# A change to a kernel

A Trainium2 kernel in raw Bass. Each change is traced through the code before it is run; then its result is given, and at the end why.

## The inputs

From the reference program:

~~~python
kernel_name = 'mk_adj_resnorm_d2_adj_128_bf9c23'
~~~

The reference program's inputs, by name, type and shape:

~~~text
x: float32 [8192, 128]
adj: float32 [8192, 8192]
L0_gnn_kernel: float32 [128, 128]
L0_gnn_bias: float32 [128]
L0_gnn_beta: float32 [8192]
L1_gnn_edge_index: int32 [2, 100]
L1_gnn_L: float32 [2, 2]
L1_gnn_mass: float32 [8192]
L1_gnn_evals0: float32 [64]
L1_gnn_evals1: float32 [128]
L1_gnn_diffusion_time: float32 [2, 128]
~~~

## The kernel

This version passes the check below. Parts that the changes do not touch are left out, as marked.

~~~python
from contextlib import ExitStack
import concourse.bass as bass
from concourse import mybir
F32 = mybir.dt.float32
F32R = mybir.dt.float32r
ALU = mybir.AluOpType
ACT = mybir.ActivationFunctionType
AX = mybir.AxisListType
P = 128
N = 8192
F = 128
W = 512
TILES = N // P
BLOCKS = N // W
SUB = W // P
CHUNK = SUB * W
HALF = CHUNK // 2
RAW = 8
SPLIT = 4
LEAD = 3
HELD = 3
EPS = 1e-5
BODY = [("A", c) for c in range(HELD)]
# ... lines 24 to 27 left out
LAST_BODY = list(BODY)
BODY += [("T", t) for t in range(LEAD)]
L = len(BODY)
assert L == 2 * BLOCKS and BODY.index(("T", BLOCKS - HELD)) + RAW == L and L % RAW == 0
GAP_HEAD = RAW - HELD - LEAD
GAP_LAST = L - len(LAST_BODY)
HEAD = BLOCKS + GAP_HEAD + LEAD
PASSES = BLOCKS - 2
LAST = HEAD + PASSES * L
TAIL = LAST + L
FINAL = TAIL + BLOCKS
ITEMS = [("T", t) for t in range(BLOCKS)] + [None] * GAP_HEAD + [("T", t) for t in range(LEAD)]
ITEMS += BODY * PASSES + LAST_BODY + [None] * GAP_LAST
ITEMS += [("A", c) for c in range(BLOCKS)] + [("Z", g) for g in range(BLOCKS * BLOCKS)]
def is_loaded(n):
    return ITEMS[n] is not None and not (ITEMS[n][0] == "A" and ITEMS[n][1] < HELD)
def is_turned(item):
    return item[0] == "T" and item[1] >= BLOCKS - HELD
LOADS = [sum(is_loaded(n) for n in range(at % RAW, at + 1, RAW)) for at in range(len(ITEMS))]
STEPS = [0]
for item in ITEMS:
    STEPS.append(STEPS[-1] + (item is not None and item[0] == "T"))
STEPS = STEPS[1:]
def missing_after(n):
    count = 0
    while n + 1 + count < len(ITEMS) and ITEMS[n + 1 + count] is None:
        count += 1
    return count
def build(nc, adj_t, adj_n, x_tiles, x_blocks, beta_mass, gnn_kernel, bias, evals0, evals1, times, x1_store, out):
    with ExitStack() as ctx:
        def sb(name, shape, dt=F32):
            return ctx.enter_context(nc.sbuf_tensor(name, shape, dt))
        def pb(name, shape):
            return ctx.enter_context(nc.psum_tensor(name, shape, F32))
        def sem(name):
            return ctx.enter_context(nc.semaphore(name))
        raw = sb("raw", [P, RAW, CHUNK])
        hi = sb("hi", [P, SPLIT, HALF], F32R)
        lo = sb("lo", [P, SPLIT, HALF], F32R)
        w_hi = sb("w_hi", [P, TILES * F], F32R)
        w_lo = sb("w_lo", [P, TILES * F], F32R)
        spec = sb("spec", [P, N])
        y_hi = sb("y_hi", [P, W], F32R)
        y_lo = sb("y_lo", [P, W], F32R)
        xi = sb("xi", [P, W])
        work = sb("work", [P, W])
        rows = sb("rows", [P, W])
        rows_end = sb("rows_end", [P, W])
        rows_held = sb("rows_held", [P, SUB, P // 2])
        k_sb = sb("k_sb", [P, F])
        bias_sb = sb("bias_sb", [P, F])
        ident = sb("ident", [P, P])
        ones = sb("ones", [P, 1])
# ... lines 81 to 85 left out
        deg_held = sb("deg_held", [P, SUB])
# ... lines 87 to 90 left out
        var = sb("var", [P, SUB])
        root = sb("root", [P, SUB])
        quot = sb("quot", [P, SUB])
        rstd = sb("rstd", [P, SUB])
# ... lines 95 to 99 left out
        turned = pb("turned", [P, 4, W])
        kout = pb("kout", [P, W])
        degp = turned[:, 3, 0:SUB]
        acc_end = [acc, kout]
        s_raw = [sem(f"s_raw{i}") for i in range(RAW)]
        s_hi = sem("s_hi")
        s_lo = sem("s_lo")
        s_half = sem("s_half")
        s_rows = sem("s_rows")
        s_x = [sem(f"s_quarter{i}") for i in range(4)]
        s_whi = sem("s_whi")
        s_wlo = sem("s_wlo")
        s_zero = sem("s_zero")
        s_share = sem("s_share")
        s_fold = sem("s_fold")
        s_turn = sem("s_turn")
        s_evals = sem("s_evals")
        s_const = sem("s_const")
# ... lines 118 to 123 left out
        s_agg = sem("s_agg")
        s_aggc = sem("s_aggc")
        s_kout = sem("s_kout")
# ... lines 127 to 129 left out
        s_y = sem("s_y")
# ... lines 131 to 140 left out
        s_fin = sem("s_fin")
        s_out = sem("s_out")
        CONSTS = 3
        CHAIN = 15
        CHAIN_END = 9
        FEATURES_AT, BEGIN_AT = len(LAST_BODY) - 2, L - 1
        TURN_AT, SUM_AT, ROOT_AT, OUT_AT = 3, 6, 8, 11
        Z_TURN, Z_SPLIT = 3, 6
        out_blocks = out.rearrange("(b k p) f -> b p k f", k=SUB, p=P)
        block = ctx.enter_context(nc.Block())
        def landed(eng, q, m):
            per_pass = 0 if isinstance(m, int) else LOADS[q + L] - LOADS[q]
            eng.wait_ge(s_raw[q % RAW], m * (16 * per_pass) + 16 * LOADS[q])
        def halves(q, m, h):
            return m * (2 * L) + 2 * q + h + 1
        def turns(q, m, h):
            count = sum(item is not None and is_turned(item) for item in ITEMS[:q])
            return m * (2 * HELD) + 2 * count + h + 1
        def step_for(q, h):
            return 1 + (2 * missing_after(q) if h else 0)
        @block.sync
        def _(sp):
            def load(src, index, q, m):
                n = q if isinstance(m, int) else q + L
                before = n - RAW
                while before >= 0 and ITEMS[before] is None:
                    before -= RAW
                if before >= 0 and ITEMS[before][0] == "T":
                    count = SUB * STEPS[before]
                    sp.wait_ge(s_rows, count if isinstance(m, int) else m * (SUB * BLOCKS) + count - SUB * BLOCKS)
                elif before >= 0:
                    count = 2 * before + 2
                    sp.wait_ge(s_lo, count if isinstance(m, int) else m * (2 * L) + count - 2 * L)
                sp.dma_start(raw[:, q % RAW, :], src[bass.ds(index, 1), :, :].rearrange("a p n -> p (a n)"))\
                  .then_inc(s_raw[q % RAW], 16)
            def load_step(t, block_at, q, m):
                if t < BLOCKS - HELD:
                    load(adj_t, block_at + t + HELD, q, m)
                else:
                    load(adj_n, block_at + t + HELD - BLOCKS, q, m)
            for n in range(HEAD):
                if n < 4:
                    quarter = slice(n * N // 4, (n + 1) * N // 4)
                    sp.dma_start(spec[:, quarter], x_tiles[:, quarter]).then_inc(s_x[n], 16)
                if ITEMS[n] is not None:
                    load_step(ITEMS[n][1], BLOCKS * (n >= BLOCKS), n, 0)
            def one_pass(order, q0, m, block_at):
                for q, (kind, t) in enumerate(order):
                    if kind == "A":
                        if t >= HELD:
                            load(adj_n, block_at + t, q0 + q, m)
                    else:
                        load_step(t, block_at + (BLOCKS if t >= LEAD else 2 * BLOCKS), q0 + q, m)
            one_pass(BODY, HEAD, 0, 0)
            with sp.Fori(1, PASSES) as m:
                one_pass(BODY, HEAD, m, m * BLOCKS)
            one_pass(LAST_BODY, LAST, 0, PASSES * BLOCKS)
            for c in range(HELD, BLOCKS):
                load(adj_n, (BLOCKS - 1) * BLOCKS + c, TAIL + c, 0)
            def final(q0, m, first):
                for g in range(BLOCKS):
                    load(adj_t, m * (2 * BLOCKS) + first + g, q0 + g, m)
            final(FINAL, 0, 0)
            with sp.Fori(0, (BLOCKS - 2) // 2) as m:
                final(FINAL + BLOCKS, m, BLOCKS)
                final(FINAL + 2 * BLOCKS, m, 2 * BLOCKS)
            final(FINAL + (BLOCKS - 1) * BLOCKS, 0, (BLOCKS - 1) * BLOCKS)
            sp.wait_ge(s_out, 16 * BLOCKS)
            sp.wait_ge(s_x1, 16 * BLOCKS)
        @block.gpsimd
        def _(pool):
            nc.gpsimd.memset(ones[:, :], 1.0).then_inc(s_ones, 1)
            nc.gpsimd.memset(ident[:, :], 0.0).then_inc(s_ident, 1)
            pool.wait_ge(s_ident, 1)
            nc.gpsimd.affine_select(out=ident[:, :], in_=ident[:, :], compare_op=ALU.not_equal, fill=1.0,
                                    base=0, pattern=[[-1, P]], channel_multiplier=1).then_inc(s_ident, 1)
            def add_rows(t, q, m, s):
                if is_turned(("T", t)):
                    landed(pool, q, m)
                else:
                    pool.wait_ge(s_lo, halves(q, m, 1))
                before = m * (SUB * BLOCKS) + SUB * (STEPS[q] - 1)
                head = isinstance(m, int) and m + s == 0
                held = is_turned(("T", t))
                if held:
                    tile = raw[:, q % RAW, :].rearrange("p (k c f) -> p c k f", k=SUB, f=P)
                    total = rows[:, :].rearrange("p (k f) -> p k f", f=P)
                    first, last = t == BLOCKS - HELD, t == BLOCKS - 1
                else:
                    tile = raw[:, q % RAW, :].rearrange("p (k w) -> p k w", w=W)
                    total = rows[:, :]
                    first, last = t == 0, t == BLOCKS - HELD - 1
                for k in range(SUB):
                    if first and k == 0:
                        continue
                    if first and k == 1:
                        if q > 0:
                            pool.wait_ge(s_rows, before)
                        if t == 0 and not head:
                            pool.wait_ge(s_fold, m + s)
                        nc.gpsimd.tensor_tensor(total, tile[:, 0], tile[:, 1], ALU.add).then_inc(s_rows, 2)
                        continue
                    pool.wait_ge(s_rows, before + k)
                    target = total
                    if last and not held and k == SUB - 1:
                        target = rows_end[:, :]
                        if not head:
                            pool.wait_ge(s_kout, m + s)
                    if head and not held and k == SUB - 1:
                        pool.wait_ge(s_share, t + 1)
                        if last:
                            nc.gpsimd.tensor_tensor(target, total, rows_end[:, :], ALU.add).then_inc(s_rows, 1)
                        else:
                            pool.sem_inc(s_rows, 1)
                        continue
                    nc.gpsimd.tensor_tensor(target, total, tile[:, k], ALU.add).then_inc(s_rows, 1)
                if held and last:
                    pool.wait_ge(s_rows, before + SUB)
                    if not head:
                        pool.wait_ge(s_y, m + s)
                    nc.gpsimd.tensor_tensor(rows_held[:, :, :], total[:, :, 0:P // 2], total[:, :, P // 2:P],
                                            ALU.add).then_inc(s_fold, 1)
            for n in range(HEAD):
                if ITEMS[n] is not None:
                    add_rows(ITEMS[n][1], n, 0, n // BLOCKS)
            def one_pass(order, q0, m, s):
                for q, (kind, t) in enumerate(order):
                    if kind == "T":
                        add_rows(t, q0 + q, m, s + (0 if t >= LEAD else 1))
            with pool.Fori(0, PASSES) as m:
                one_pass(BODY, HEAD, m, 1)
            one_pass(LAST_BODY, LAST, 0, BLOCKS - 1)
            pool.wait_ge(s_exp, 2)
            pool.wait_ge(s_fold, BLOCKS)
            for c in range(BLOCKS):
                if c:
                    pool.wait_ge(s_coef, c * (SUB + 1))
                for k in range(SUB):
                    nc.gpsimd.tensor_scalar(rows[:, k * P:(k + 1) * P], e1, e0[:, c * SUB + k:c * SUB + k + 1],
                                            None, ALU.mult).then_inc(s_coef, 1)
                pool.wait_ge(s_coef, c * (SUB + 1) + SUB)
                pool.wait_ge(s_added, (BLOCKS - 1) * BLOCKS + c + 1)
                nc.gpsimd.tensor_tensor(spec[:, c * W:(c + 1) * W], rows[:, :], spec[:, c * W:(c + 1) * W],
                                        ALU.mult).then_inc(s_coef, 1)
        @block.scalar
        def _(act):
            act.dma_start(k_sb[:, :], gnn_kernel).then_inc(s_const, 16)
            act.dma_start(bias_sb[:, :], bias.partition_broadcast(P)).then_inc(s_const, 16)
            act.dma_start(t_sb[:, :], times).then_inc(s_const, 16)
            def split(q, m, item):
                turn = is_turned(item)
                if not turn:
                    landed(act, q, m)
                for h in range(2):
                    if not (isinstance(m, int) and 2 * q + h < SPLIT):
                        act.wait_ge(s_half, halves(q, m, h) - SPLIT)
                    if turn:
                        act.wait_ge(s_turn, turns(q, m, h))
                        src = turned[:, 2 * h:2 * h + 2, :].rearrange("p a w -> p (a w)")
                    else:
                        src = raw[:, q % RAW, h * HALF:(h + 1) * HALF]
                    nc.scalar.activation(hi[:, (2 * q + h) % SPLIT, :], src, ACT.Copy).then_inc(s_hi, step_for(q, h))
            def load_block(m, s):
                if not (isinstance(m, int) and s + m == 0):
                    act.wait_ge(s_y, m + s)
                act.dma_start(xi[:, :], x_blocks[bass.ds(m + s, 1), :, :].rearrange("a p n -> p (a n)"))\
                   .then_inc(s_xi, 16)
                act.dma_start(bm[:, :], beta_mass[bass.ds(m + s, 1), :, :].rearrange("a p n -> p (a n)"))\
                   .then_inc(s_xi, 16)
            def diag(m, s):
                act.wait_ge(s_xi, m * 32 + 32 * (s + 1))
                if not (isinstance(m, int) and s + m == 0):
                    act.wait_ge(s_x1, m * 16 + 16 * s)
                for k in range(SUB):
                    nc.scalar.activation(work[:, k * P:(k + 1) * P], ident[:, :], ACT.Copy,
                                         scale=bm[:, k:k + 1]).then_inc(s_diag, 1)
            def copy_agg(m, s, bank):
                act.wait_ge(s_agg, m + s + 1)
                nc.scalar.activation(work[:, :], bank, ACT.Copy).then_inc(s_aggc, 1)
            def take_root(m, nth):
                act.wait_ge(s_var, m + nth + 1)
                nc.scalar.activation(root[:, :], var[:, :], ACT.Sqrt).then_inc(s_root, 1)
            def store_x1(m, s):
                act.wait_ge(s_y, m + s + 1)
                act.dma_start(x1_store[bass.ds(m + s, 1), :, :].rearrange("a p n -> p (a n)"), work[:, :])\
                   .then_inc(s_x1, 16)
            load_block(0, 0)
            for n in range(HEAD):
                if n < 4:
                    quarter = slice(n * N // 4, (n + 1) * N // 4)
                    act.wait_ge(s_x[n], 16)
                    nc.scalar.activation(w_hi[:, quarter], spec[:, quarter], ACT.Copy).then_inc(s_whi, 1)
                if ITEMS[n] is not None:
                    split(n, 0, ITEMS[n])
                if n == 4:
                    act.wait_ge(s_ident, 2)
                    diag(0, 0)
                if n == HEAD - 2:
                    copy_agg(0, 0, part[:, 0, :])
            take_root(0, 0)
            def one_pass(order, q0, m, s):
                for q, item in enumerate(order):
                    split(q0 + q, m, item)
                    if q == 4:
                        store_x1(m, s)
                        load_block(m, s + 1)
                    if q == 10:
                        diag(m, s + 1)
                    if q == FEATURES_AT + 1:
                        copy_agg(m, s + 1, acc[:, :])
                take_root(m, s + 1)
            with act.Fori(0, PASSES) as m:
                one_pass(BODY, HEAD, m, 0)
            one_pass(LAST_BODY, LAST, 0, PASSES)
            def split_z(c):
                act.wait_ge(s_zt, c + 1)
                nc.scalar.activation(w_hi[:, c * W:(c + 1) * W], turned[:, c % 2, :], ACT.Copy).then_inc(s_zhi, 1)
            for e in range(2 * BLOCKS):
                split(TAIL + e, 0, ITEMS[TAIL + e])
# ... lines 360 to 370 left out
            def finish(g, m, j, b):
# ... lines 372 to 386 left out
                if g == BLOCKS - 1:
                    act.wait_ge(s_out, m * 32 + 16 * (j + 1))
            def final(q0, m, j, b):
                for g in range(BLOCKS):
                    split(q0 + g, m, ("Z", g))
                    finish(g, m, j, b)
# ... lines 393 to 399 left out
        def _(dve):
            chain = [0]
            def link(ins, base):
                chain[0] += 1
                ins.then_inc(s_dve, 1)
                dve.wait_ge(s_dve, base + chain[0])
            def split(q, m, item):
                for h in range(2):
                    dve.wait_ge(s_hi, halves(q, m, h))
                    if is_turned(item):
                        src = turned[:, 2 * h:2 * h + 2, :].rearrange("p a w -> p (a w)")
                    else:
                        src = raw[:, q % RAW, h * HALF:(h + 1) * HALF]
                    nc.vector.tensor_tensor(lo[:, (2 * q + h) % SPLIT, :], src,
                                            hi[:, (2 * q + h) % SPLIT, :].bitcast(F32), ALU.subtract)\
                      .then_inc(s_lo, step_for(q, h))
            def add_part(m, s, c, q):
                dve.wait_ge(s_half, halves(q, m, 1))
                if c > 0:
                    dve.wait_ge(s_added, m * BLOCKS + s * BLOCKS + c)
                here = spec[:, (c % BLOCKS) * W:(c % BLOCKS + 1) * W]
                nc.vector.tensor_tensor(here, part[:, c % 2, :], here, ALU.add).then_inc(s_added, 1)
            def statistics(src, base):
                for k in range(SUB):
                    ins = nc.vector.bn_stats(stats[:, k, :], src[:, k * F:(k + 1) * F])
                link(ins, base)
                nc.vector.tensor_tensor(mean[:, :], stats[:, :, 1], stats[:, :, 4], ALU.add)
                nc.vector.tensor_tensor(gap[:, :], stats[:, :, 1], stats[:, :, 4], ALU.subtract)
                link(nc.vector.tensor_tensor(var[:, :], stats[:, :, 2], stats[:, :, 5], ALU.add), base)
                nc.vector.tensor_scalar(mean[:, :], mean[:, :], 0.5, None, ALU.mult)
                nc.vector.tensor_scalar(var[:, :], var[:, :], 1.0 / F, EPS, ALU.mult, ALU.add)
                link(nc.vector.scalar_tensor_tensor(out=quot[:, :], in0=gap[:, :], scalar=0.25, in1=gap[:, :],
                                                    op0=ALU.mult, op1=ALU.mult), base)
                nc.vector.tensor_tensor(var[:, :], var[:, :], quot[:, :], ALU.add).then_inc(s_var, 1)
            def reciprocal_root(m, nth, base):
                dve.wait_ge(s_root, m + nth + 1)
                link(nc.vector.reciprocal(rstd[:, :], root[:, :]), base)
                link(nc.vector.tensor_tensor(quot[:, :], var[:, :], rstd[:, :], ALU.mult), base)
                link(nc.vector.tensor_tensor(quot[:, :], quot[:, :], root[:, :], ALU.add), base)
                link(nc.vector.tensor_scalar(quot[:, :], quot[:, :], 0.5, None, ALU.mult), base)
                link(nc.vector.reciprocal(rstd[:, :], quot[:, :]), base)
            def centre(dst, src, k):
                return nc.vector.tensor_scalar(dst[:, k * F:(k + 1) * F], src[:, k * F:(k + 1) * F],
                                               mean[:, k:k + 1], rstd[:, k:k + 1], ALU.subtract, ALU.mult)
            def layer0(m, s):
                chain[0] = 0
                base = m * CHAIN + s * CHAIN
                dve.wait_ge(s_kout, m + s + 1)
                dve.wait_ge(s_xi, m * 32 + 32 * (s + 1))
                dve.wait_ge(s_fold, m + s + 1)
                nc.vector.tensor_reduce(deg_held[:, :], rows_held[:, :, :], AX.X, ALU.add)
                link(nc.vector.tensor_tensor(deg[:, :], degp, bm[:, 0:SUB], ALU.add), base)
                link(nc.vector.tensor_tensor(deg[:, :], deg[:, :], deg_held[:, :], ALU.add), base)
                link(nc.vector.reciprocal(inv[:, :], deg[:, :]), base)
                for k in range(SUB):
                    cols = slice(k * F, (k + 1) * F)
                    ins = nc.vector.scalar_tensor_tensor(out=work[:, cols], in0=kout[:, cols], scalar=inv[:, k:k + 1],
                                                         in1=xi[:, cols], op0=ALU.mult, op1=ALU.add)
                link(ins, base)
                for k in range(SUB):
                    cols = slice(k * F, (k + 1) * F)
                    ins = nc.vector.tensor_tensor(work[:, cols], work[:, cols], bias_sb[:, :], ALU.add)
                link(ins, base)
                statistics(work, base)
            def layer0_end(m, s):
                base = m * CHAIN + s * CHAIN
                reciprocal_root(m, s, base)
                for k in range(SUB):
                    ins = centre(work, work, k)
                link(ins, base)
                for k in range(SUB):
                    cols = slice(k * F, (k + 1) * F)
                    ins = nc.vector.tensor_scalar(y_hi[:, cols], work[:, cols], bm[:, SUB + k:SUB + k + 1],
                                                  None, ALU.mult)
                link(ins, base)
                for k in range(SUB):
                    cols = slice(k * F, (k + 1) * F)
                    ins = nc.vector.scalar_tensor_tensor(out=y_lo[:, cols], in0=work[:, cols],
                                                         scalar=bm[:, SUB + k:SUB + k + 1],
                                                         in1=y_hi[:, cols].bitcast(F32),
                                                         op0=ALU.mult, op1=ALU.subtract)
                ins.then_inc(s_y, 1)
                assert chain[0] == CHAIN
            dve.wait_ge(s_const, 16 * CONSTS)
            nc.vector.tensor_scalar(t_sb[:, :], t_sb[:, :], -1.0, None, ALU.mult).then_inc(s_negt, 1)
            for n in range(HEAD):
                if n < 4:
                    quarter = slice(n * N // 4, (n + 1) * N // 4)
                    dve.wait_ge(s_whi, n + 1)
                    nc.vector.tensor_tensor(w_lo[:, quarter], spec[:, quarter], w_hi[:, quarter].bitcast(F32),
                                            ALU.subtract).then_inc(s_wlo, 1)
                if ITEMS[n] is not None:
                    split(n, 0, ITEMS[n])
                if n < BLOCKS - HELD:
                    tile = raw[:, n % RAW, (SUB - 1) * W:SUB * W]
                    if n == 0:
                        nc.vector.tensor_copy(rows_end[:, :], tile).then_inc(s_share, 1)
                    else:
                        dve.wait_ge(s_share, n)
                        nc.vector.tensor_tensor(rows_end[:, :], rows_end[:, :], tile, ALU.add).then_inc(s_share, 1)
                if n == BLOCKS - 1:
                    dve.wait_ge(s_wlo, 4)
                    nc.vector.memset(spec[:, :], 0.0).then_inc(s_zero, 1)
            layer0(0, 0)
            layer0_end(0, 0)
            dve.wait_ge(s_zero, 1)
            def one_pass(order, q0, m, s):
                for q, item in enumerate(order):
                    if q == BEGIN_AT:
                        layer0(m, s + 1)
                    split(q0 + q, m, item)
                    if q >= 2 and order[q - 2][0] == "A":
                        add_part(m, s, order[q - 2][1], q0 + q - 2)
                for q in range(len(order) - 2, len(order)):
                    if order[q][0] == "A":
                        add_part(m, s, order[q][1], q0 + q)
                if len(order) <= BEGIN_AT:
                    layer0(m, s + 1)
                layer0_end(m, s + 1)
# ... lines 519 to 521 left out
            for e in range(2 * BLOCKS):
# ... lines 523 to 525 left out
                if 0 <= e - Z_SPLIT < BLOCKS:
                    c = e - Z_SPLIT
                    dve.wait_ge(s_zhi, c + 1)
                    nc.vector.tensor_tensor(w_lo[:, c * W:(c + 1) * W], turned[:, c % 2, :],
                                            w_hi[:, c * W:(c + 1) * W].bitcast(F32), ALU.subtract).then_inc(s_zlo, 1)
            def finish(g, m, j, b):
                base = BLOCKS * CHAIN + m * (2 * CHAIN_END) + j * CHAIN_END
# ... lines 533 to 538 left out
                if g == ROOT_AT:
                    reciprocal_root(m * 2, BLOCKS + j, base)
                    for k in range(SUB):
                        ins = centre(fin[:, b, :], x1_in[:, b, :], k)
                    ins.then_inc(s_fin, 1)
                    assert chain[0] == CHAIN_END
            def final(q0, m, j, b):
                for g in range(BLOCKS):
                    split(q0 + g, m, ("Z", g))
                    finish(g, m, j, b)
# ... lines 549 to 555 left out
        def _(pe):
            def multiply(dst, left_hi, left_lo, first_tile, q, m, start, stop, ahead=None):
                for h in range(2):
                    at = (2 * q + h) % SPLIT
                    pe.wait_ge(s_hi, halves(q, m, h))
                    for k in range(2):
                        cols = slice((first_tile + 2 * h + k) * P, (first_tile + 2 * h + k + 1) * P)
                        moving = hi[:, at, k * W:(k + 1) * W]
                        nc.tensor.matmul(dst, left_hi[:, cols], moving, start=(start and h == 0 and k == 0), stop=False)
                        nc.tensor.matmul(dst, left_lo[:, cols], moving, start=False, stop=False)
                    pe.wait_ge(s_lo, halves(q, m, h))
                    for k in range(2):
                        cols = slice((first_tile + 2 * h + k) * P, (first_tile + 2 * h + k + 1) * P)
                        ins = nc.tensor.matmul(dst, left_hi[:, cols], lo[:, at, k * W:(k + 1) * W],
                                               start=False, stop=(stop and h == 1 and k == 1))
                    ins.then_inc(s_half, step_for(q, h))
                    if ahead is not None and is_turned(ahead):
                        turn_half(ahead, q + 2, m, h)
            def turn_half(item, q, m, h):
                landed(pe, q, m)
                if item[1] > BLOCKS - HELD:
                    pe.wait_ge(s_lo, halves(q - 1, m, h))
                for k in range(2):
                    for b in range(SUB):
                        at = b * W + (2 * h + k) * P
                        turn = nc.tensor.transpose(turned[:, 2 * h + k, b * P:(b + 1) * P],
                                                   raw[:, q % RAW, at:at + P], ident[:, :])
                turn.then_inc(s_turn, 1)
            def first_product(t, q, m, s, bank, ahead=None):
                if t == 0 and not (isinstance(m, int) and m + s < 2):
                    pe.wait_ge(s_aggc, m + s)
                multiply(bank, w_hi, w_lo, SUB * ((t + HELD) % BLOCKS), q, m, t == 0, False, ahead)
                if t == BLOCKS - 1:
                    pe.wait_ge(s_diag, m * SUB + SUB * (s + 1))
                    for k in range(SUB):
                        cols = slice(k * P, (k + 1) * P)
                        ins = nc.tensor.matmul(bank[:, cols], xi[:, cols], work[:, cols],
                                               start=False, stop=(k == SUB - 1))
                    ins.then_inc(s_agg, 1)
            def feature_product(m, s):
                pe.wait_ge(s_aggc, m + s + 1)
                pe.wait_ge(s_rows, m * (SUB * BLOCKS) + SUB * BLOCKS * (s + 1))
                for k in range(SUB):
                    cols = slice(k * P, (k + 1) * P)
                    nc.tensor.matmul(kout[:, k * F:(k + 1) * F], work[:, cols], k_sb[:, :], start=True, stop=True)
                for k in range(SUB):
                    ins = nc.tensor.matmul(turned[:, 3, k:k + 1], rows_end[:, k * P:(k + 1) * P], ones[:, :],
                                           start=True, stop=True)
                ins.then_inc(s_kout, 1)
            def second_product(c, q, m, s, ahead=None):
                if c == 0:
                    pe.wait_ge(s_y, m + s + 1)
                if c >= 2:
                    pe.wait_ge(s_added, m * BLOCKS + s * BLOCKS + c - 1)
                multiply(part[:, c % 2, :], y_hi, y_lo, 0, q, m, True, True, ahead)
            pe.wait_ge(s_const, 16 * CONSTS)
            pe.wait_ge(s_ones, 1)
            pe.wait_ge(s_ident, 2)
            for n in range(HEAD):
                if ITEMS[n] is None:
                    continue
                t = ITEMS[n][1]
                if n < BLOCKS:
                    pe.wait_ge(s_wlo, max(u + HELD for u in range(n + 1) if u < BLOCKS - HELD) // 4 + 1)
                    first_product(t, n, 0, 0, part[:, 0, :], ITEMS[n + 2] if n + 2 < BLOCKS else None)
                else:
                    first_product(t, n, 0, 1, acc[:, :])
                    if t == 0:
                        feature_product(0, 0)
            def one_pass(order, q0, m, s):
                for q, (kind, t) in enumerate(order):
                    ahead = order[q + 2] if q + 2 < len(order) else None
                    if kind == "A":
                        second_product(t, q0 + q, m, s, ahead)
                    elif t >= LEAD:
                        first_product(t, q0 + q, m, s + 1, acc[:, :], ahead)
                    else:
                        first_product(t, q0 + q, m, s + 2, acc[:, :], ahead)
                    if q == FEATURES_AT:
                        feature_product(m, s + 1)
# ... lines 636 to 654 left out
            def finish(g, m, j, b):
                if g == TURN_AT:
                    pe.wait_ge(s_res, m * 2 + j + 1)
                    for k in range(SUB):
                        cols = slice(k * P, (k + 1) * P)
                        turn = nc.tensor.transpose(turned[:, 2 + b, cols], res_t[:, b, cols], ident[:, :])
                    turn.then_inc(s_rt, 1)
            def final(q0, m, j, b):
                for g in range(BLOCKS):
                    multiply(acc_end[1 - b][:, :], w_hi, w_lo, SUB * g, q0 + g, m, g == 0, g == BLOCKS - 1)
                    finish(g, m, j, b)
# ... lines 666 to 670 left out
def kernel(**inputs):
# ... lines 672 to 691 left out
    args = [nc.dram_tensor(name, a.shape, F32, kind="ExternalInput").ap() for name, a in arrays.items()]
    args.append(nc.dram_tensor("x1_store", (BLOCKS, P, SUB * F), F32).ap())
    args.append(nc.dram_tensor("out", (N, F), F32, kind="ExternalOutput").ap())
# ... lines 695 to 698 left out
~~~

## The check

Each version is built for the chip and then run in the instruction-level simulator with its race detector on. The run must end, and the outputs must be finite and agree with the reference within bounds. A version can fail by a data race, a semaphore race, a deadlock, NaN or inf, wrong values, a read of memory that it has not written, or a refusal by the build. The simulator fills memory that was never written with NaN and refuses most reads of bytes that still belong to an earlier tile.

## Change 1, to the kernel above

~~~diff
--- before.py
+++ after.py
@@ -44,10 +44,17 @@
 def is_turned(item):
     return item[0] == "T" and item[1] >= BLOCKS - HELD
 LOADS = [sum(is_loaded(n) for n in range(at % RAW, at + 1, RAW)) for at in range(len(ITEMS))]
-STEPS = [0]
-for item in ITEMS:
-    STEPS.append(STEPS[-1] + (item is not None and item[0] == "T"))
-STEPS = STEPS[1:]
+def running(marks):
+    counts, count = [], 0
+    for mark in marks:
+        count += bool(mark)
+        counts.append(count)
+    return counts
+STEPS = running(item is not None and item[0] == "T" and not is_turned(item) for item in ITEMS)
+GPSIMD_LOW = {("A", c) for c in (1, 3, 13, 14, 15)}
+BY_GPSIMD = [h == 1 and n < TAIL and ITEMS[n] in GPSIMD_LOW for n in range(len(ITEMS)) for h in range(2)]
+LOW_GPSIMD = running(BY_GPSIMD)
+LOW_VECTOR = running(ITEMS[u // 2] is not None and not BY_GPSIMD[u] for u in range(len(BY_GPSIMD)))
 def missing_after(n):
     count = 0
     while n + 1 + count < len(ITEMS) and ITEMS[n + 1 + count] is None:
@@ -71,9 +78,9 @@
         y_lo = sb("y_lo", [P, W], F32R)
         xi = sb("xi", [P, W])
         work = sb("work", [P, W])
-        rows = sb("rows", [P, W])
-        rows_end = sb("rows_end", [P, W])
-        rows_held = sb("rows_held", [P, SUB, P // 2])
+        rows = sb("rows", [P, 2 * W])
+        held_sums = sb("held_sums", [P, SUB, HELD])
+        unused = sb("unused", [P, W], mybir.dt.bfloat16)
         k_sb = sb("k_sb", [P, F])
         bias_sb = sb("bias_sb", [P, F])
         ident = sb("ident", [P, P])
@@ -104,6 +111,7 @@
         s_raw = [sem(f"s_raw{i}") for i in range(RAW)]
         s_hi = sem("s_hi")
         s_lo = sem("s_lo")
+        s_lo_pool = sem("s_lo_pool")
         s_half = sem("s_half")
         s_rows = sem("s_rows")
         s_x = [sem(f"s_quarter{i}") for i in range(4)]
@@ -111,7 +119,8 @@
         s_wlo = sem("s_wlo")
         s_zero = sem("s_zero")
         s_share = sem("s_share")
-        s_fold = sem("s_fold")
+        s_held = sem("s_held")
+        s_xb = sem("s_xb")
         s_turn = sem("s_turn")
         s_evals = sem("s_evals")
         s_const = sem("s_const")
@@ -141,9 +150,10 @@
         s_fin = sem("s_fin")
         s_out = sem("s_out")
         CONSTS = 3
-        CHAIN = 15
-        CHAIN_END = 9
-        FEATURES_AT, BEGIN_AT = len(LAST_BODY) - 2, L - 1
+        CHAIN = 13
+        CHAIN_END = 8
+        FEATURES_AT, BEGIN_AT = len(LAST_BODY) - 2, L - 2
+        BIAS_AT = FEATURES_AT
         TURN_AT, SUM_AT, ROOT_AT, OUT_AT = 3, 6, 8, 11
         Z_TURN, Z_SPLIT = 3, 6
         out_blocks = out.rearrange("(b k p) f -> b p k f", k=SUB, p=P)
@@ -156,21 +166,31 @@
         def turns(q, m, h):
             count = sum(item is not None and is_turned(item) for item in ITEMS[:q])
             return m * (2 * HELD) + 2 * count + h + 1
+        def wait_low(eng, q, m, h):
+            u = 2 * q + h
+            done, counts = (s_lo_pool, LOW_GPSIMD) if BY_GPSIMD[u] else (s_lo, LOW_VECTOR)
+            per_pass = 0 if isinstance(m, int) else counts[u + 2 * L] - counts[u]
+            eng.wait_ge(done, m * per_pass + counts[u])
         def step_for(q, h):
             return 1 + (2 * missing_after(q) if h else 0)
         @block.sync
         def _(sp):
             def load(src, index, q, m):
-                n = q if isinstance(m, int) else q + L
-                before = n - RAW
+                in_loop = not isinstance(m, int)
+                before = (q + L if in_loop else q) - RAW
                 while before >= 0 and ITEMS[before] is None:
                     before -= RAW
-                if before >= 0 and ITEMS[before][0] == "T":
-                    count = SUB * STEPS[before]
-                    sp.wait_ge(s_rows, count if isinstance(m, int) else m * (SUB * BLOCKS) + count - SUB * BLOCKS)
-                elif before >= 0:
-                    count = 2 * before + 2
-                    sp.wait_ge(s_lo, count if isinstance(m, int) else m * (2 * L) + count - 2 * L)
+                if before >= 0:
+                    u = 2 * before + 1
+                    if ITEMS[before][0] == "T":
+                        done, count, per_pass = s_rows, 2 * STEPS[before], 2 * (BLOCKS - HELD)
+                    elif BY_GPSIMD[u]:
+                        done, count, per_pass = s_lo_pool, LOW_GPSIMD[u], len(GPSIMD_LOW)
+                    elif before < TAIL:
+                        done, count, per_pass = s_lo, LOW_VECTOR[u], 2 * L - len(GPSIMD_LOW)
+                    else:
+                        done, count, per_pass = s_lo, LOW_VECTOR[u], 2 * L
+                    sp.wait_ge(done, m * per_pass + count - per_pass if in_loop else count)
                 sp.dma_start(raw[:, q % RAW, :], src[bass.ds(index, 1), :, :].rearrange("a p n -> p (a n)"))\
                   .then_inc(s_raw[q % RAW], 16)
             def load_step(t, block_at, q, m):
@@ -215,63 +235,54 @@
             nc.gpsimd.affine_select(out=ident[:, :], in_=ident[:, :], compare_op=ALU.not_equal, fill=1.0,
                                     base=0, pattern=[[-1, P]], channel_multiplier=1).then_inc(s_ident, 1)
             def add_rows(t, q, m, s):
-                if is_turned(("T", t)):
-                    landed(pool, q, m)
+                wait_low(pool, q, m, 1)
+                before = m * (2 * (BLOCKS - HELD)) + 2 * (STEPS[q] - 1)
+                head = isinstance(m, int) and m + s == 0
+                first, second = raw[:, q % RAW, 0:HALF], raw[:, q % RAW, HALF:CHUNK]
+                if t == 0:
+                    if not head:
+                        pool.wait_ge(s_kout, m + s)
+                    nc.gpsimd.tensor_tensor(rows[:, :], first, second, ALU.add).then_inc(s_rows, 2)
+                    return
+                pool.wait_ge(s_rows, before)
+                nc.gpsimd.tensor_tensor(rows[:, :], rows[:, :], first, ALU.add).then_inc(s_rows, 1)
+                pool.wait_ge(s_rows, before + 1)
+                if head:
+                    pool.wait_ge(s_share, t)
+                    nc.gpsimd.tensor_tensor(rows[:, 0:W], rows[:, 0:W], second[:, 0:W], ALU.add).then_inc(s_rows, 1)
                 else:
-                    pool.wait_ge(s_lo, halves(q, m, 1))
-                before = m * (SUB * BLOCKS) + SUB * (STEPS[q] - 1)
-                head = isinstance(m, int) and m + s == 0
-                held = is_turned(("T", t))
-                if held:
-                    tile = raw[:, q % RAW, :].rearrange("p (k c f) -> p c k f", k=SUB, f=P)
-                    total = rows[:, :].rearrange("p (k f) -> p k f", f=P)
-                    first, last = t == BLOCKS - HELD, t == BLOCKS - 1
-                else:
-                    tile = raw[:, q % RAW, :].rearrange("p (k w) -> p k w", w=W)
-                    total = rows[:, :]
-                    first, last = t == 0, t == BLOCKS - HELD - 1
-                for k in range(SUB):
-                    if first and k == 0:
-                        continue
-                    if first and k == 1:
-                        if q > 0:
-                            pool.wait_ge(s_rows, before)
-                        if t == 0 and not head:
-                            pool.wait_ge(s_fold, m + s)
-                        nc.gpsimd.tensor_tensor(total, tile[:, 0], tile[:, 1], ALU.add).then_inc(s_rows, 2)
-                        continue
-                    pool.wait_ge(s_rows, before + k)
-                    target = total
-                    if last and not held and k == SUB - 1:
-                        target = rows_end[:, :]
-                        if not head:
-                            pool.wait_ge(s_kout, m + s)
-                    if head and not held and k == SUB - 1:
-                        pool.wait_ge(s_share, t + 1)
-                        if last:
-                            nc.gpsimd.tensor_tensor(target, total, rows_end[:, :], ALU.add).then_inc(s_rows, 1)
-                        else:
-                            pool.sem_inc(s_rows, 1)
-                        continue
-                    nc.gpsimd.tensor_tensor(target, total, tile[:, k], ALU.add).then_inc(s_rows, 1)
-                if held and last:
-                    pool.wait_ge(s_rows, before + SUB)
-                    if not head:
-                        pool.wait_ge(s_y, m + s)
-                    nc.gpsimd.tensor_tensor(rows_held[:, :, :], total[:, :, 0:P // 2], total[:, :, P // 2:P],
-                                            ALU.add).then_inc(s_fold, 1)
+                    nc.gpsimd.tensor_tensor(rows[:, :], rows[:, :], second, ALU.add).then_inc(s_rows, 1)
+            def low(q, m):
+                pool.wait_ge(s_hi, halves(q, m, 1))
+                wait_low(pool, q, m, 0)
+                u = 2 * q + 1
+                nc.gpsimd.tensor_tensor(lo[:, u % SPLIT, :], raw[:, q % RAW, HALF:CHUNK],
+                                        hi[:, u % SPLIT, :].bitcast(F32), ALU.subtract).then_inc(s_lo_pool, 1)
+            def add_bias(m, s):
+                pool.wait_ge(s_agg, m + s + 1)
+                nc.gpsimd.tensor_tensor(xi[:, :].rearrange("p (k f) -> p k f", f=F),
+                                        xi[:, :].rearrange("p (k f) -> p k f", f=F),
+                                        bias_sb[:, :].unsqueeze(1).to_broadcast([P, SUB, F]), ALU.add).then_inc(s_xb, 1)
+            pool.wait_ge(s_const, 16 * CONSTS)
             for n in range(HEAD):
-                if ITEMS[n] is not None:
+                if ITEMS[n] is not None and not is_turned(ITEMS[n]):
                     add_rows(ITEMS[n][1], n, 0, n // BLOCKS)
+                if n == BLOCKS:
+                    add_bias(0, 0)
             def one_pass(order, q0, m, s):
-                for q, (kind, t) in enumerate(order):
-                    if kind == "T":
+                for q, item in enumerate(order):
+                    kind, t = item
+                    if kind == "T" and not is_turned(item):
                         add_rows(t, q0 + q, m, s + (0 if t >= LEAD else 1))
+                    if item in GPSIMD_LOW:
+                        low(q0 + q, m)
+                    if q == BIAS_AT:
+                        add_bias(m, s)
             with pool.Fori(0, PASSES) as m:
                 one_pass(BODY, HEAD, m, 1)
             one_pass(LAST_BODY, LAST, 0, BLOCKS - 1)
             pool.wait_ge(s_exp, 2)
-            pool.wait_ge(s_fold, BLOCKS)
+            pool.wait_ge(s_y, BLOCKS)
             for c in range(BLOCKS):
                 if c:
                     pool.wait_ge(s_coef, c * (SUB + 1))
@@ -280,7 +291,7 @@
                                             None, ALU.mult).then_inc(s_coef, 1)
                 pool.wait_ge(s_coef, c * (SUB + 1) + SUB)
                 pool.wait_ge(s_added, (BLOCKS - 1) * BLOCKS + c + 1)
-                nc.gpsimd.tensor_tensor(spec[:, c * W:(c + 1) * W], rows[:, :], spec[:, c * W:(c + 1) * W],
+                nc.gpsimd.tensor_tensor(spec[:, c * W:(c + 1) * W], rows[:, 0:W], spec[:, c * W:(c + 1) * W],
                                         ALU.mult).then_inc(s_coef, 1)
         @block.scalar
         def _(act):
@@ -300,6 +311,19 @@
                     else:
                         src = raw[:, q % RAW, h * HALF:(h + 1) * HALF]
                     nc.scalar.activation(hi[:, (2 * q + h) % SPLIT, :], src, ACT.Copy).then_inc(s_hi, step_for(q, h))
+                    if sums:
+                        held_row_sum(m, *sums.pop(0))
+                if turn:
+                    sums.extend((q, item[1] - BLOCKS + HELD, k) for k in range(SUB))
+                    if len(sums) == SUB:
+                        held_row_sum(m, *sums.pop(0))
+            sums = []
+            def held_row_sum(m, q, i, k):
+                before = SUB * sum(item is not None and is_turned(item) for item in ITEMS[:q]) + k
+                if before > 0:
+                    act.wait_ge(s_held, m * (SUB * HELD) + before)
+                nc.scalar.activation(unused[:, :], raw[:, q % RAW, k * W:(k + 1) * W], ACT.Copy,
+                                     accum_out=held_sums[:, k, i:i + 1]).then_inc(s_held, 1)
             def load_block(m, s):
                 if not (isinstance(m, int) and s + m == 0):
                     act.wait_ge(s_y, m + s)
@@ -337,6 +361,8 @@
                     diag(0, 0)
                 if n == HEAD - 2:
                     copy_agg(0, 0, part[:, 0, :])
+            while sums:
+                held_row_sum(0, *sums.pop(0))
             take_root(0, 0)
             def one_pass(order, q0, m, s):
                 for q, item in enumerate(order):
@@ -348,6 +374,8 @@
                         diag(m, s + 1)
                     if q == FEATURES_AT + 1:
                         copy_agg(m, s + 1, acc[:, :])
+                while sums:
+                    held_row_sum(m, *sums.pop(0))
                 take_root(m, s + 1)
             with act.Fori(0, PASSES) as m:
                 one_pass(BODY, HEAD, m, 0)
@@ -405,6 +433,8 @@
                 dve.wait_ge(s_dve, base + chain[0])
             def split(q, m, item):
                 for h in range(2):
+                    if BY_GPSIMD[2 * q + h]:
+                        continue
                     dve.wait_ge(s_hi, halves(q, m, h))
                     if is_turned(item):
                         src = turned[:, 2 * h:2 * h + 2, :].rearrange("p a w -> p (a w)")
@@ -412,7 +442,7 @@
                         src = raw[:, q % RAW, h * HALF:(h + 1) * HALF]
                     nc.vector.tensor_tensor(lo[:, (2 * q + h) % SPLIT, :], src,
                                             hi[:, (2 * q + h) % SPLIT, :].bitcast(F32), ALU.subtract)\
-                      .then_inc(s_lo, step_for(q, h))
+                      .then_inc(s_lo, 1)
             def add_part(m, s, c, q):
                 dve.wait_ge(s_half, halves(q, m, 1))
                 if c > 0:
@@ -434,9 +464,10 @@
             def reciprocal_root(m, nth, base):
                 dve.wait_ge(s_root, m + nth + 1)
                 link(nc.vector.reciprocal(rstd[:, :], root[:, :]), base)
-                link(nc.vector.tensor_tensor(quot[:, :], var[:, :], rstd[:, :], ALU.mult), base)
-                link(nc.vector.tensor_tensor(quot[:, :], quot[:, :], root[:, :], ALU.add), base)
-                link(nc.vector.tensor_scalar(quot[:, :], quot[:, :], 0.5, None, ALU.mult), base)
+                link(nc.vector.scalar_tensor_tensor(out=quot[:, :], in0=var[:, :], scalar=0.5, in1=rstd[:, :],
+                                                    op0=ALU.mult, op1=ALU.mult), base)
+                link(nc.vector.scalar_tensor_tensor(out=quot[:, :], in0=root[:, :], scalar=0.5, in1=quot[:, :],
+                                                    op0=ALU.mult, op1=ALU.add), base)
                 link(nc.vector.reciprocal(rstd[:, :], quot[:, :]), base)
             def centre(dst, src, k):
                 return nc.vector.tensor_scalar(dst[:, k * F:(k + 1) * F], src[:, k * F:(k + 1) * F],
@@ -446,8 +477,9 @@
                 base = m * CHAIN + s * CHAIN
                 dve.wait_ge(s_kout, m + s + 1)
                 dve.wait_ge(s_xi, m * 32 + 32 * (s + 1))
-                dve.wait_ge(s_fold, m + s + 1)
-                nc.vector.tensor_reduce(deg_held[:, :], rows_held[:, :, :], AX.X, ALU.add)
+                dve.wait_ge(s_held, m * (SUB * HELD) + SUB * HELD * (s + 1))
+                dve.wait_ge(s_xb, m + s + 1)
+                nc.vector.tensor_reduce(deg_held[:, :], held_sums[:, :, :], AX.X, ALU.add)
                 link(nc.vector.tensor_tensor(deg[:, :], degp, bm[:, 0:SUB], ALU.add), base)
                 link(nc.vector.tensor_tensor(deg[:, :], deg[:, :], deg_held[:, :], ALU.add), base)
                 link(nc.vector.reciprocal(inv[:, :], deg[:, :]), base)
@@ -455,10 +487,6 @@
                     cols = slice(k * F, (k + 1) * F)
                     ins = nc.vector.scalar_tensor_tensor(out=work[:, cols], in0=kout[:, cols], scalar=inv[:, k:k + 1],
                                                          in1=xi[:, cols], op0=ALU.mult, op1=ALU.add)
-                link(ins, base)
-                for k in range(SUB):
-                    cols = slice(k * F, (k + 1) * F)
-                    ins = nc.vector.tensor_tensor(work[:, cols], work[:, cols], bias_sb[:, :], ALU.add)
                 link(ins, base)
                 statistics(work, base)
             def layer0_end(m, s):
@@ -490,16 +518,19 @@
                                             ALU.subtract).then_inc(s_wlo, 1)
                 if ITEMS[n] is not None:
                     split(n, 0, ITEMS[n])
-                if n < BLOCKS - HELD:
+                if 1 <= n < BLOCKS - HELD:
                     tile = raw[:, n % RAW, (SUB - 1) * W:SUB * W]
-                    if n == 0:
-                        nc.vector.tensor_copy(rows_end[:, :], tile).then_inc(s_share, 1)
+                    if n == 1:
+                        nc.vector.tensor_copy(kout[:, :], tile).then_inc(s_share, 1)
                     else:
-                        dve.wait_ge(s_share, n)
-                        nc.vector.tensor_tensor(rows_end[:, :], rows_end[:, :], tile, ALU.add).then_inc(s_share, 1)
+                        dve.wait_ge(s_share, n - 1)
+                        nc.vector.tensor_tensor(kout[:, :], kout[:, :], tile, ALU.add).then_inc(s_share, 1)
                 if n == BLOCKS - 1:
                     dve.wait_ge(s_wlo, 4)
                     nc.vector.memset(spec[:, :], 0.0).then_inc(s_zero, 1)
+            dve.wait_ge(s_rows, 2 * (BLOCKS - HELD))
+            dve.wait_ge(s_share, BLOCKS - HELD - 1)
+            nc.vector.tensor_tensor(rows[:, W:2 * W], rows[:, W:2 * W], kout[:, :], ALU.add).then_inc(s_share, 1)
             layer0(0, 0)
             layer0_end(0, 0)
             dve.wait_ge(s_zero, 1)
@@ -563,7 +594,7 @@
                         moving = hi[:, at, k * W:(k + 1) * W]
                         nc.tensor.matmul(dst, left_hi[:, cols], moving, start=(start and h == 0 and k == 0), stop=False)
                         nc.tensor.matmul(dst, left_lo[:, cols], moving, start=False, stop=False)
-                    pe.wait_ge(s_lo, halves(q, m, h))
+                    wait_low(pe, q, m, h)
                     for k in range(2):
                         cols = slice((first_tile + 2 * h + k) * P, (first_tile + 2 * h + k + 1) * P)
                         ins = nc.tensor.matmul(dst, left_hi[:, cols], lo[:, at, k * W:(k + 1) * W],
@@ -574,7 +605,7 @@
             def turn_half(item, q, m, h):
                 landed(pe, q, m)
                 if item[1] > BLOCKS - HELD:
-                    pe.wait_ge(s_lo, halves(q - 1, m, h))
+                    wait_low(pe, q - 1, m, h)
                 for k in range(2):
                     for b in range(SUB):
                         at = b * W + (2 * h + k) * P
@@ -594,13 +625,16 @@
                     ins.then_inc(s_agg, 1)
             def feature_product(m, s):
                 pe.wait_ge(s_aggc, m + s + 1)
-                pe.wait_ge(s_rows, m * (SUB * BLOCKS) + SUB * BLOCKS * (s + 1))
+                pe.wait_ge(s_rows, m * (2 * (BLOCKS - HELD)) + 2 * (BLOCKS - HELD) * (s + 1))
+                if isinstance(m, int) and m + s == 0:
+                    pe.wait_ge(s_share, BLOCKS - HELD)
                 for k in range(SUB):
                     cols = slice(k * P, (k + 1) * P)
                     nc.tensor.matmul(kout[:, k * F:(k + 1) * F], work[:, cols], k_sb[:, :], start=True, stop=True)
                 for k in range(SUB):
-                    ins = nc.tensor.matmul(turned[:, 3, k:k + 1], rows_end[:, k * P:(k + 1) * P], ones[:, :],
-                                           start=True, stop=True)
+                    for a in range(2):
+                        ins = nc.tensor.matmul(turned[:, 3, k:k + 1], rows[:, a * W + k * P:a * W + (k + 1) * P],
+                                               ones[:, :], start=(a == 0), stop=(a == 1))
                 ins.then_inc(s_kout, 1)
             def second_product(c, q, m, s, ahead=None):
                 if c == 0:
~~~

### Trace

1. Hunks, in order.
- `STEPS` counts only unturned T items; new `GPSIMD_LOW`, `BY_GPSIMD`, `LOW_GPSIMD`, `LOW_VECTOR`.
- `rows` becomes [P, 1024]; `rows_end`, `rows_held` go; `held_sums` [P,4,3] and bf16 `unused` come.
- `s_lo_pool`, `s_held`, `s_xb` added, `s_fold` removed.
- CHAIN 13, CHAIN_END 8, BEGIN_AT L-2, BIAS_AT.
- `wait_low`; `load` picks its wait from `ITEMS[before]`.
- GpSimd: new `add_rows` (turned items skipped), `low`, `add_bias` into `xi`.
- ScalarE: `held_row_sum` reads `raw`, accumulates into `held_sums`.
- VectorE: `split` skips GpSimd halves, shorter `reciprocal_root`, bias link gone, head share summed in PSUM `kout`.
- TensorE: `wait_low`, new `s_rows` count, degree matmuls in pairs.

2. Numbers. BLOCKS=16, L=32, SUB=4, HALF=1024, GAP_HEAD=2, HEAD=21. ITEMS 0..15 are T0..T15, 16 and 17 are None, 18..20 are T0..T2. Turned items are T13, T14, T15, at 13, 14, 15, in slots 5, 6, 7. The assert puts T13 at BODY index 24, and BODY ends with T0..T2 at 29..31. BODY lines 24 to 27 are left out, so the places of T14, T15 and the later A items are not printed.

3. Chains. `layer0` loses one link and `reciprocal_root` one: 15-2=13. `finish` loses one: 9-1=8. Both constants agree with the asserts. The new formula is 0.5*var*rstd + 0.5*root, the same value as before.

4. Space. `rows` grows 2048 B, `unused` adds 1024 B, `held_sums` 48 B; `rows_end` frees 2048 B, `rows_held` 1024 B. Net growth is 48 B. `kout` is written by VectorE in fp32, with one PSUM input per instruction, which is legal. GpSimd operands `lo`, `raw`, `hi`, `xi`, `bias_sb`, `rows` are all SBUF.

5. `s_rows` counts. Each unturned T item adds 2. Head: T0..T12 give 26, and items 18..20 give 28, 30, 32. `STEPS[12..17]`=13. For q=18, t=0, `add_rows` waits `s_kout >= 1`. `feature_product(0,0)` waits `s_rows >= 26` and `s_share >= 13`. Shares n=1..12 give 12; the final add makes 13 after `dve.wait_ge(s_rows, 26)`.

6. Is there a cycle in the head? VectorE issues that final add after its splits of 18, 19, 20. TensorE issues `feature_product(0,0)` after item 18, before 19. VectorE's split of 20 needs `s_hi` at 41, 42; ScalarE's split(20) waits `s_half >= halves(20,0,h) - 4` = 37, 38, which item 18's multiply gives before `feature_product`. The load of 20 has `before`=12 and waits `s_rows >= 26`, the load of 19 waits 24, the load of 18 waits 22. `copy_agg` at n=19 needs `s_agg`, given by T15. All reachable, so no cycle.

7. Head values. T0 adds both halves across 1024 columns; later items add `first` in full, the third quarter to `rows[:, 0:W]`, and the fourth through `kout`, starting at n=1. All four quarters of each tile are counted once, and the paired matmuls fold both halves of `rows`. Each pair closes before the next `start` clears the bank's bits, which leaves data in place.

8. Slot reuse after a turned item. `load` for `ITEMS[before][0] == "T"` waits `s_rows >= 2 * STEPS[before]`, turned or not. In the old code GpSimd summed turned tiles too, so `s_rows` counted them; that wait went with the removed block. Now `STEPS[13]`=`STEPS[14]`=`STEPS[15]`=13, so the wait is 26, the value reached when T12 is summed, and it says nothing about readers of slots 5, 6, 7.

9. Who reloads these slots? Slots 5, 6, 7 come next at 21, 22, 23 = A0, A1, A2, which are not loaded (`t >= HELD` fails): they use the turned tiles still in place. The next loads are at 29, 30, 31 with `before` = 21, 22, 23, A items. Their waits are `s_lo >= LOW_VECTOR[43]`, `s_lo_pool >= 1` (A1), `s_lo >= LOW_VECTOR[47]`. In the body, T13 at index 24 is followed 8 later by A0 of the next pass, as the assert states. So the weak wait of step 8 is not used for a load directly after T13; the suspicion moves to the readers of the A items.

10. Do those waits cover `held_row_sum`? ScalarE drains `while sums` before `take_root`, and VectorE's `layer0` waits `s_held >= 12(s+1)`. Its splits of A0..A2 follow `layer0` in queue order, and the A items also need `s_hi` from later ScalarE instructions. For A1, `low` waits `wait_low(pool, q, m, 0)`, a VectorE increment after that `s_held` wait. The reload is ordered behind the sums.

11. A1's slot, high half by GpSimd: load of 30 waits `s_lo_pool`; `low` waited `s_hi` for h=1 and `s_lo` for h=0, so all readers are covered. `lo[:, u % 4]` reuse is covered through `s_hi`, which ScalarE raised after `s_half - SPLIT`. For an unturned T slot, `add_rows` begins with `wait_low(pool, q, m, 1)`, and in the head `s_share >= t` covers VectorE's fourth-quarter read of item t. The per-pass counts 26, 5 and 59 agree with 13 T items, 5 halves and 64-5.

12. Has the turned tile landed when ScalarE sums it? `split` skips `landed`, but waits `s_turn`, raised by transposes after `landed(pe, q, m)`. `sums` is extended after both halves. Ordered through TensorE. Writes to `unused` are chained by `s_held >= before`. The next pass's write of `held_sums` against VectorE's `tensor_reduce`: ScalarE passes `store_x1` with `s_y >= m+s+1` at q=4, before T13 at 24.

13. `rows` rewritten at t=0: waits `s_kout >= m+s`, raised by the last degree matmul; the Trainium skill, TensorE: Matmul & The Clock Gate, states matmuls end in program order. In the body T0 is at 29; `feature_product` sits at FEATURES_AT=27 and needs `s_rows` through T12 only. The old `pool.wait_ge(s_rows, before)` at the first add is gone, but TensorE waited on that count before `s_kout`. Covered.

14. Can the `s_rows` waits be met ambiguously? The +2 at q=18 (26 to 28) follows `s_kout`, which follows TensorE's wait on 26 and, through `s_share` 13, VectorE's. SP waits only even totals. Each increment is chained behind the previous one by a wait.

15. `add_bias` writes `xi` after `s_agg >= m+s+1`, raised by the matmul that last reads `xi`; that matmul waited `s_diag`, which followed `s_xi`. `layer0` waits `s_xb`; `load_block` waits `s_y`. In the body `s_agg` comes from T15, before FEATURES_AT. Closed.

16. PSUM banks. `degp` is `turned[:, 3]`. The old `s_rows` wait in `feature_product` included T15; now `s_aggc` follows T15's multiply, which waited `wait_low(pe, q, m, 1)`, so VectorE has finished reading bank 3. `turn_half` for T13 has no `wait_low`; the read of `degp` in `layer0` precedes `s_y`, which TensorE waits at A0. `kout` in the head is VectorE's alone until `s_share >= 13`. With BEGIN_AT=30, `layer0` precedes the split of T1; it needs `s_held` to count all 12 sums.

17. Are all 12 sums issued by then? One pops after T13, two in each later split half pair. If T15 is at index 28 or lower: after T13 3 remain; with 29 items in LAST_BODY, indices 24..28 hold T13, T14, T15 and two others. `s_agg` is needed at 27, so T15 is at most 27. Pops: 1 at 24, then 2 each at 25..29 gives 11, the twelfth at h=0 of index 30. An extra pop when `len(sums) == SUB` can only bring this earlier. ScalarE's split(30, h=0) waits `s_half` for item 28, h=0, which needs of VectorE only work before `layer0`. Reached, so no deadlock.

18. Weighing. No certain fault was found. The riskiest new access is `held_row_sum` reading `raw` against the reload, closed by `dve.wait_ge(s_held, m * (SUB * HELD) + SUB * HELD * (s + 1))` ahead of the A splits. Residual risk lies in GpSimd writing F32R `lo`, the accumulator write's completion, and the unprinted BODY order. The forecast is a pass.

Verdict before the run: it passes the check (chance of passing: 62 in 100).

### Result

The version passed the check.

## Why change 1 passed

A near version failed with a data race:

~~~text
RaceCondition: Single-core race (core 0)
WRITE(unused) without proper synchronization with prior op WRITE(unused) which is Activation instruction #42, but this WRITE is only synchronized with Activation instructions through #40.
Prior Instruction I-1493 : ACT Activation out=[dt.bfloat16@unused_set:[[512, 128], [1, 512]], dt.float32@held_sums_set:[[12, 128], [1, 1]]] in=[dt.float32@raw_set+10240:[[16384, 128], [1, 512]], 0, 1, 0] func=ActivationFunctionType.Copy  update:S[s_held]++1
[cut]
~~~

From that version to this one:

~~~diff
--- before.py
+++ after.py
@@ -320,4 +320,7 @@
             sums = []
             def held_row_sum(m, q, i, k):
+                before = SUB * sum(item is not None and is_turned(item) for item in ITEMS[:q]) + k
+                if before > 0:
+                    act.wait_ge(s_held, m * (SUB * HELD) + before)
                 nc.scalar.activation(unused[:, :], raw[:, q % RAW, k * W:(k + 1) * W], ACT.Copy,
                                      accum_out=held_sums[:, k, i:i + 1]).then_inc(s_held, 1)
~~~

The change passes because repeated writes to `unused` are chained. Every `held_row_sum` writes the whole of `unused`, 512 bf16 columns, and two of them can follow each other on ScalarE with only one `split` copy between them or none. The near version had no wait there. The message names the earlier write, I-1493, with outputs `unused` and `held_sums`. It reads `raw` at offset 10240 = 5 × 2048, which is slot 5, k=0, the first sum of T13. That is Activation #42, while the next write was synchronized only through #40.

The added lines close this. `act.wait_ge(s_held, m * (SUB * HELD) + before)` makes sum number `before` wait until all earlier sums have raised `s_held` on completion: the second sum waits for 1, the twelfth for 11, and each pass adds 12.

The rule comes from the message: on ScalarE, a write after a write of the same bytes needs a wait or an explicit drain, and queue order does not count. The Trainium skill, PSUM — Partial Sum Buffer, calls the ScalarE queue strict FIFO. Nothing reads `unused`, so harm on the chip is unlikely (not run). The simulator pass settles nothing about the chip.

The trace in hindsight. The forecast was right. Step 12 decided it: "Writes to `unused` are chained by `s_held >= before`" is the wait whose absence raced. Step 18 ranked the `raw` reload as riskier. Step 10 is false for the loop: "`layer0` waits `s_held >= 12(s+1)`"; the wait is 12m + 12(s+1). Step 17's "`s_agg` is needed at 27" is true: `feature_product` there waits `s_aggc`, which `copy_agg` raises after `s_agg`. Its bound of 27 for T15 follows from that, but the exact place of T15, as in step 15's "before FEATURES_AT", rested on left-out BODY lines. Step 3's count for `finish` also rested on left-out lines. The result settles, for the simulator only, the doubts on GpSimd writing `lo`, the accumulator write and the BODY order.

To carry over. When a change adds accumulating activations that share a throwaway output such as `unused`, check that a wait or an explicit drain orders each write after the previous one's completion, since the race detector does not accept queue order on ScalarE.
